# A change to a kernel

A Trainium2 kernel in raw Bass. Each change is traced through the code before it is run; then its result is given, and at the end why.

## The inputs

From the reference program:

~~~python
kernel_name = 'mk_adaln_ffn_d1_seqx_r4_d07a2f'
~~~

The reference program's inputs, by name, type and shape:

~~~text
x: float32 [64, 64, 1024]
cond_512: float32 [64, 128]
L0_cond_weights: float32 [4, 64, 64, 3]
L0_cond_biases: float32 [4, 64]
L0_cond_mod_w: float32 [4, 64, 128]
L0_cond_mod_b: float32 [4, 64]
L0_ffn_W_up: float32 [1024, 1024]
L0_ffn_gate_w: float32 [4, 1024]
L0_ffn_expert_bias: float32 [4]
L0_ffn_lora_A: float32 [4, 8, 1024]
L0_ffn_lora_B: float32 [4, 1024, 8]
~~~

## The kernel

This version passes the check below. Parts that the changes do not touch are left out, as marked.

~~~python
from contextlib import ExitStack
import concourse.bass as bass
from concourse import mybir
F32 = mybir.dt.float32
F32R = mybir.dt.float32r
ALU = mybir.AluOpType
ACT = mybir.ActivationFunctionType
AX_X = mybir.AxisListType.X
P = 128
HI, LO = 0, 1
def adaln_ffn_kernel(
    nc: bass.Bass,
# ... lines 13 to 24 left out
):
    B, C, T = x.shape
    L, _, _, K = conv_w.shape
    D = cond.shape[1]
    E = gate_w.shape[0]
    R = lora_A.shape[1]
    ER = E * R
    PAIRS = B // 2
    S = T // 2
    SB = S // P
    CH = 2 * SB
    GA = E + ER
    NW = GA + T
    SCALE = float(1.0 / (C * K) ** 0.5)
    EPS = 1e-8
# ... lines 40 to 46 stand in the diff
    with ctx:
        def sb(name, shape, dt=F32):
            return ctx.enter_context(nc.sbuf_tensor(name, shape, dt))
        def pb(name):
            return ctx.enter_context(nc.psum_tensor(name, [P, 512], F32))
        def sem(name):
            return ctx.enter_context(nc.semaphore(name))
        ga_nat = sb("ga_nat", [GA, T])
        lb_nat = sb("lb_nat", [P, HB, E, R])
        ebias = sb("ebias", [P, E])
        ident = sb("ident", [P, P])
        smallT = sb("smallT", [P, 2 * L])
        d_all = sb("d_all", [P, L, B])
        s0 = sb("s0", [P, B])
        E1 = sb("E1", [P, B])
        E2 = sb("E2", [P, B])
        E3 = sb("E3", [P, B])
        b0d = sb("b0d", [P, B])
        h_col = sb("h_col", [P, 2, B])
        y_fix = sb("y_fix", [P, 3, B])
        stat = sb("stat", [P, 2, 8, P], F32R)
        t_const = sb("t_const", [P, 4, C])
        condT = sb("condT", [D, B])
        s_all = sb("s_all", [P, L, B])
        var = sb("var", [P, L, B])
        rt_tmp = sb("rt_tmp", [P, L, B])
# ... lines 73 to 75 left out
        stat32 = sb("stat32", [P, 8, P])
        V1n = sb("V1n", [C, M, C])
        v_int = sb("v_int", [P, B])
        w_sq = wT[:, 0:L * C * K // P, :]
        s2 = sb("s2", [P, B])
        s3 = sb("s3", [P, B])
        u_bias = sb("u_bias", [P, B])
        u_bias8 = sb("u_bias8", [P, B])
        v_bias = sb("v_bias", [P, B])
        WT = sb("WT", [P, 2, CH, NW], F32R)
        with ExitStack() as early:
            w_nat = early.enter_context(nc.sbuf_tensor("w_nat", [P, L, C * K], F32))
            modw_nat = early.enter_context(nc.sbuf_tensor("modw_nat", [P, 2, D], F32))
            modwT = early.enter_context(nc.sbuf_tensor("modwT", [D, L, 2, C], F32))
            s_sq = early.enter_context(nc.sbuf_tensor("s_sq", [P, L, B], F32))
        BT = sb("BT", [3 * ER, T], F32R)
        lb3 = sb("lb3", [P, HB, 3, ER], F32R)
        first_w = sb("first_w", [P, E])
        X = sb("X", [P, 2, T + 2])
        XS = sb("XS", [P, 2, 2, 3, S // 2], F32R)
        H = sb("H", [P, 2, 2 * (S + 4)])
        G = sb("G", [P, 2, 2, 3, S // 2 + 2], F32R)
        TT = sb("TT", [P, 2, 2, 4 * C], F32R)
        Q = sb("Q", [P, 2, 5 * C], F32R)
        R32 = sb("R32", [P, 12 * C])
        with ExitStack() as early:
            w2_sum = early.enter_context(nc.sbuf_tensor("w2_sum", [P, L, C], F32))
            w2_sumT = early.enter_context(nc.sbuf_tensor("w2_sumT", [C, L, P], F32))
            w_dup = early.enter_context(nc.sbuf_tensor("w_dup", [P, L * K, 2, C], F32))
            cond_nat = early.enter_context(nc.sbuf_tensor("cond_nat", [C, D], F32))
            small = early.enter_context(nc.sbuf_tensor("small", [2 * L, P], F32))
        RR = sb("RR", [P, 2, 2, 12 * C], F32R)
        mid = sb("mid", [P, S])
        with ExitStack() as edge:
            def tmp(name, shape, dt=F32):
                return edge.enter_context(nc.sbuf_tensor(name, shape, dt))
            x_edge = tmp("x_edge", [C, EDGES, B, 6])
            v_tab = tmp("v_tab", [P, 3, P])
            y_tab = tmp("y_tab", [P, 4, P])
# ... lines 115 to 118 left out
            v_edge = tmp("v_edge", [P, EDGES, 4, B])
        Y = sb("Y", [P, 2, S])
        YT = sb("YT", [P, 2, 2, CH, P], F32R)
        rows = sb("rows", [P, 3, T])
# ... lines 123 to 133 left out
        qB, yB, tB = pb("qB"), pb("yB"), pb("tB")
        fB = [pb("zB"), pb("f1B"), pb("f2B")]
        l_mod = sem("l_mod")
        l_w = sem("l_w")
        l_bias = sem("l_bias")
# ... lines 139 to 141 left out
        l_lb = sem("l_lb")
# ... lines 143 to 156 left out
        var_ready = sem("var_ready")
        root_ready = sem("root_ready")
        l0_tables = sem("l0_tables")
        l0_sum = sem("l0_sum")
        s0_ready = sem("s0_ready")
        scales_ready = sem("scales_ready")
        v1_ready = sem("v1_ready")
        v3_ready = sem("v3_ready")
        act_tables = sem("act_tables")
        stat_hi = sem("stat_hi")
        stat_lo = sem("stat_lo")
# ... lines 168 to 170 left out
        h_col_ready = sem("h_col_ready")
        ue_psum = sem("ue_psum")
        ue_ready = sem("ue_ready")
# ... lines 174 to 179 left out
        wt_psum = sem("wt_psum")
        wt_hi = sem("wt_hi")
        wt_lo = sem("wt_lo")
# ... lines 183 to 195 left out
        z_psum = sem("z_psum")
        z_chain = sem("z_chain")
        zm_ready = sem("zm_ready")
        zt_psum = sem("zt_psum")
# ... lines 200 to 208 stand in the diff
            c0, o0 = CH // 2 * (h % 2), GA + P * (h // 2)
            return WT[:, part, c0:c0 + CH // 2, o0:o0 + P]
        def col(tab, i, a):
            return tab[:, bass.ds(i * 2 + a, 1)]
        x_conv = x.rearrange("(i a) c t -> i c a t", a=2)
        x_rows = x.rearrange("(i a) c t -> i (a c) t", a=2)
        out_rows = out.rearrange("(i a) c t -> i (a c) t", a=2)
        block = ctx.enter_context(nc.Block())
        @block.sync
# ... lines 218 to 229 stand in the diff
            load_x(0)
            sp.dma_start(wup_nat[:, 0, :], W_up[0:P, :]).then_inc(l_wup[0], 16)
            sp.dma_start(x_edge[:, 0, :, :], x[:, :, 0:6].rearrange("b c t -> c b t")).then_inc(l_edge, 16)
            sp.dma_start(x_edge[:, 1, :, :], x[:, :, T - 6:T].rearrange("b c t -> c b t")).then_inc(l_edge, 16)
            for n in range(1, 3):
                sp.dma_start(wup_nat[:, n, :], W_up[P * n:P * n + P, :]).then_inc(l_wup[n], 16)
            sp.dma_start(ebias[:], expert_bias.partition_broadcast(P)).then_inc(l_ga, 16)
            sp.dma_start(ga_nat[0:E, :], gate_w).then_inc(l_ga, 16)
            sp.dma_start(ga_nat[E:GA, :], lora_A.rearrange("e r h -> (e r) h")).then_inc(l_ga, 16)
# ... lines 239 to 245 stand in the diff
                    load_x(1)
            def step(i, par, load=True, xr=True, store=True):
                if load:
                    sp.wait_ge(xs_lo, upto(i + 1, 1))
                    load_x(i + 2)
                if store:
                    sp.wait_ge(added, i * 3)
# ... lines 253 to 259 stand in the diff
                step(k * 2 + 2, 0)
                step(k * 2 + 3, 1)
            step(PAIRS - 2, 0, load=False)
            step(PAIRS - 1, 1, load=False)
            step(PAIRS, 0, load=False, xr=False)
            for par in range(2):
                sp.wait_ge(out_stored[par], 16 * (PAIRS // 2))
        @block.gpsimd
        def _(pool):
# ... lines 269 to 291 left out
            def x_differences(i):
                pool.wait_ge(x_landed, i * 32 + 32)
                for d in range(2):
                    ins = nc.gpsimd.tensor_tensor(X[:, :, 2 * d + 1:T:4], X[:, :, 4 * d:4 * d + T - 3:4], X[:, :, 2:T:4],
                                                  ALU.subtract)
                ins.then_inc(x_diff, 1)
            def h_columns(i, a):
                pool.wait_ge(h_out, upto(i, a))
                nc.gpsimd.tensor_copy(H[:, a, 2:2 * S + 3:2 * S].unsqueeze(2),
                                      h_col[:, :, bass.ds(i * 2 + a, 1)]).then_inc(h_cols, 1)
            def y_columns(i, a):
                pool.wait_ge(y_out, upto(i, a))
                nc.gpsimd.tensor_copy(Y[:, a, 0:S:S - 1].unsqueeze(2),
                                      y_fix[:, 0:2, bass.ds(i * 2 + a, 1)]).then_inc(y_cols, 1)
            def step(i, ahead=True):
                for a in range(2):
                    h_columns(i, a)
                if ahead:
                    x_differences(i + 1)
                for a in range(2):
                    y_columns(i, a)
            pool.wait_ge(pool_zero, 3)
# ... lines 314 to 329 stand in the diff
            with pool.Fori(1, PAIRS - 1) as i:
                step(i)
            step(PAIRS - 1, ahead=False)
        @block.scalar
        def _(act):
# ... lines 335 to 338 left out
            for i in range(L):
# ... lines 340 to 343 left out
            def taps(n):
# ... lines 345 to 347 left out
                nc.scalar.activation(wT[:, 4 * n:4 * n + 4, :], fB[n][:, :].rearrange("p (t o) -> p t o", o=P),
                                     ACT.Copy).then_inc(wT_ready, 1)
# ... lines 350 to 356 left out
            for r0, c0, tab, tap in ((0, 0, 0, 0), (C, 0, 0, 1), (C, C, 0, 0), (0, 0, 1, 2), (0, C, 1, 1), (C, C, 1, 2)):
                ins = nc.scalar.activation(stat32[r0:r0 + C, tab, c0:c0 + C], wT[r0:r0 + C, T0 + tap, c0:c0 + C], ACT.Copy)
            ins.then_inc(l0_tables, 1)
            act.wait_ge(var_ready, 1)
            nc.scalar.activation(rt_tmp[:], var[:], ACT.Sqrt).then_inc(root_ready, 1)
            taps(2)
            act.wait_ge(v1_ready, 1)
            for e in range(2):
                r = slice(C * e, C * e + C)
# ... lines 366 to 374 stand in the diff
                    nc.scalar.activation(t_const[0:C, w, :], V3T[0:C, 5 - 2 * w, :], ACT.Copy)
                    ins = nc.scalar.activation(t_const[C:P, w + 1, :], V3T[C:P, 4 - 2 * w, :], ACT.Copy)
                ins.then_inc(act_tables, 1)
                act.wait_ge(act_tables, 2)
            def edge_tables():
                act.wait_ge(pool_zero, 3)
                for r0, c0, tab, tap in ((0, 0, 0, 1), (0, C, 0, 0), (C, 0, 0, 2), (C, C, 0, 1), (C, 0, 1, 0), (0, C, 2, 2)):
                    nc.scalar.activation(v_tab[r0:r0 + C, tab, c0:c0 + C], wT[r0:r0 + C, T2 + tap, c0:c0 + C], ACT.Copy)
# ... lines 383 to 387 left out
            def split_x(i, a, first=False):
# ... lines 389 to 391 left out
                nc.scalar.activation(XS[:, a, HI, :, :], X[:, a, 1:T + 1].rearrange("p (m g) -> p g m", g=4)[:, 0:3, :],
                                     ACT.Copy, scale=col(s0, i, a)).then_inc(xs_hi, 1)
            def scale_t(i, a, first=False):
                if not first:
                    act.wait_ge(q_psum, upto(i, a) - 2)
                nc.scalar.activation(TT[:, a, HI, :], t_const[:], ACT.Copy, scale=col(E3, i, a)).then_inc(t_hi, 1)
            def h_from_psum(i):
                act.wait_ge(h_psum, i + 1)
                nc.scalar.activation(mid[:], yB[:], ACT.Copy).then_inc(h_mid, 1)
            def q_split(i, a):
                act.wait_ge(q_psum, upto(i, a))
                if not isinstance(i, int) or i or a:
                    act.wait_ge(r_psum, upto(i, a) - 1)
                nc.scalar.activation(Q[:, HI, :], qB[:, 0:5 * C], ACT.Copy, scale=col(E2, i, a)).then_inc(q_hi, 1)
# ... lines 406 to 420 left out
            def r_split(i, a, first=False):
# ... lines 422 to 424 left out
                nc.scalar.activation(RR[:, a, HI, :], R32[:], ACT.Copy).then_inc(r_hi, 1)
            def y_from_psum(i, a):
# ... lines 427 to 429 left out
                nc.scalar.activation(mid[:, 0:S // 2], hB[:, 0:S // 2], ACT.Identity,
                                     scale=d_all[:, 3, bass.ds(i * 2 + a, 1)],
                                     bias=y_fix[:, 2, bass.ds(i * 2 + a, 1)]).then_inc(y_x2, 1)
            def yt_out(i, a, par, wait=True):
# ... lines 434 to 436 left out
                nc.scalar.activation(YT[:, par, HI, :, C * a:C * a + C],
                                     tB[:, :].rearrange("p (c o) -> p c o", o=C), ACT.Copy).then_inc(yt_hi, 1)
            def step(i, par, conv=True, ffn=True, ahead=True, late=False):
                if conv:
                    q_split(i, 0)
                if ffn:
                    yt_out(i - 1, 1, 1 - par, wait=not (isinstance(i, int) and i <= 2))
                if conv:
                    h_from_psum(i)
                    if late:
                        late_bank(0)
# ... lines 448 to 453 stand in the diff
                    h_split(i, 1)
# ... lines 455 to 465 stand in the diff
                    nc.scalar.activation(zT[:], tB[0:3 * ER, 0:P], ACT.Copy).then_inc(zt_ready, 1)
                if conv:
                    if ahead:
# ... lines 469 to 471 left out
                    y_from_psum(i, 1)
                    if ahead:
                        scale_t(i + 1, 1)
# ... lines 475 to 525 stand in the diff
            step(1, 1, late=True)
            with act.Fori(0, (PAIRS - 4) // 2) as k:
                step(k * 2 + 2, 0)
# ... lines 529 to 532 left out
        @block.vector
        def _(dve):
            done = [0]
            def link(ins):
                done[0] += 1
                ins.then_inc(dve_setup, 1)
                dve.wait_ge(dve_setup, done[0])
# ... lines 540 to 548 left out
            nc.vector.tensor_reduce(w2_sum[:, :, :].rearrange("p i c -> p (i c)"),
                                    sq.rearrange("p (n k) -> p n k", k=K), AX_X, ALU.add).then_inc(w2_ready, 1)
# ... lines 551 to 559 left out
            nc.vector.tensor_scalar(s0[:], s_all[:, 0, :], SCALE, None, ALU.mult).then_inc(s0_ready, 1)
# ... lines 561 to 574 left out
            nc.vector.tensor_scalar(var[:], yB[:, 0:L * B].rearrange("p (i b) -> p i b", b=B),
                                    SCALE * SCALE, EPS, ALU.mult, ALU.add).then_inc(var_ready, 1)
            link(blur_1(1))
            link(blur_1(2))
            blur_1(3).then_inc(v1_ready, 1)
            dve.wait_ge(v1_ready, 1)
            dve.wait_ge(var_ready, 1)
            dve.wait_ge(root_ready, 1)
            link(nc.vector.reciprocal(d_all[:], rt_tmp[:]))
            dve.wait_ge(wT_ready, 3)
# ... lines 585 to 606 stand in the diff
            def edge_x():
                dve.wait_ge(l_edge, 32)
                dve.wait_ge(pool_zero, 3)
                for side in range(EDGES):
                    p0 = 1 - side
                    ins = nc.vector.tensor_tensor(xs_edge[:, side, p0:p0 + 6, :],
                                                  x_edge[:, side, :, :].rearrange("p b t -> p t b"),
                                                  over(s0, 6, slice(0, C)), ALU.mult)
                ins.then_inc(xs_edge_ready, 1)
            def edge_h():
                for side in range(EDGES):
# ... lines 618 to 621 left out
                    nc.vector.tensor_tensor(h_edge_s[:, side, p0:p0 + 5, :], h_raw[0:C, side, :, :],
                                            over(E1, 5, slice(0, C)), ALU.mult).then_inc(he_ready, 1)
                nc.vector.tensor_copy(h_col[0:C, 1, :], h_raw[0:C, 1, 4, :])
                nc.vector.tensor_copy(h_col[C:P, 0, :], h_raw[C:P, 0, 0, :]).then_inc(h_col_ready, 1)
            def edge_u():
# ... lines 627 to 634 left out
                nc.vector.tensor_tensor(u_edge[C:P, 1, 3, :], u_edge[C:P, 1, 3, :], u_bias8[C:P, :],
                                        ALU.subtract).then_inc(ue_ready, 1)
            def edge_v():
                dve.wait_ge(ve_psum, 1)
                for side in range(EDGES):
                    p0 = 1 - side
                    v = v_edge[:, side, p0:p0 + 3, :]
                    link(nc.vector.tensor_tensor(v, tB[:, 3 * B * side:3 * B * side + 3 * B].rearrange("p (t b) -> p t b", b=B),
                                                 over(E3, 3), ALU.mult))
                    nc.vector.tensor_tensor(v, v, over(v_bias, 3), ALU.add)
                link(nc.vector.tensor_tensor(v_int[:], tB[:, 6 * B:7 * B], E3[:], ALU.mult))
                nc.vector.tensor_tensor(v_int[:], v_int[:], v_bias[:], ALU.add).then_inc(ve_ready, 1)
# ... lines 647 to 653 stand in the diff
                nc.vector.scalar_tensor_tensor(XS[:, a, LO, :, :],
                                               X[:, a, 1:T + 1].rearrange("p (m g) -> p g m", g=4)[:, 0:3, :], col(s0, i, a),
                                               XS[:, a, HI, :, :].bitcast(F32), ALU.mult, ALU.subtract).then_inc(xs_lo, 1)
            def scale_t(i, a):
                dve.wait_ge(t_hi, upto(i, a))
                nc.vector.scalar_tensor_tensor(TT[:, a, LO, :], t_const[:, :, :].rearrange("p w o -> p (w o)"), col(E3, i, a),
                                               TT[:, a, HI, :].bitcast(F32), ALU.mult, ALU.subtract).then_inc(t_lo, 1)
            def h_from_psum(i, a):
                dve.wait_ge(h_mid, i + 1)
                n = S // 2
                nc.vector.scalar_tensor_tensor(H[:, a, 2:2 * S + 2:2].rearrange("p (m f) -> p f m", f=2),
                                               hrB[:, :, n * a:n * a + n], col(b0d, i, a),
                                               mid[:, n * a:n * a + n].unsqueeze(1).broadcast_to([P, 2, n]),
                                               ALU.add, ALU.add).then_inc(h_out, 1)
            def q_split(i, a):
                dve.wait_ge(q_hi, upto(i, a))
                nc.vector.scalar_tensor_tensor(Q[:, LO, :], qB[:, 0:5 * C], col(E2, i, a),
                                               Q[:, HI, :].bitcast(F32), ALU.mult, ALU.subtract).then_inc(q_lo, 1)
            def h_differences(i, a):
                dve.wait_ge(h_cols, upto(i, a))
                for d in range(2):
                    ins = nc.vector.tensor_tensor(H[:, a, 2 * d + 1:2 * S + 4:4], H[:, a, 4 * d:4 * d + 2 * S + 1:4],
                                                  H[:, a, 2:2 * S + 3:4], ALU.subtract)
                ins.then_inc(h_diff, 1)
# ... lines 678 to 709 left out
            def route(j):
# ... lines 711 to 725 left out
                nc.vector.tensor_copy(zm3[:, 0::2, :], zm[:, :].unsqueeze(1).broadcast_to([P, 2, ER])).then_inc(z_chain, 1)
                dve.wait_ge(z_chain, j * 6 + 6)
                nc.vector.tensor_tensor(zm3[:, 1, :], zm[:], zm3[:, 0, :].bitcast(F32), ALU.subtract).then_inc(zm_ready, 1)
            def add(j, r, par, k, first=False):
# ... lines 730 to 735 left out
                lo = max(n0, GA)
                nc.vector.tensor_tensor(OUT[:, par, lo - GA:n0 + n - GA], fB[r][:, lo - n0:n],
                                        XR[:, lo - GA:n0 + n - GA], ALU.add).then_inc(added, 1)
            def step(i, par, k, conv=True, ffn=True, ahead=True, late=False):
                kf = k - 1 + par
                if conv:
                    q_split(i, 0)
                if ffn:
                    yt_out(i - 1, 1, 1 - par)
                if conv:
                    h_from_psum(i, 0)
                    h_from_psum(i, 1)
                    h_differences(i, 0)
                    h_differences(i, 1)
                    if late:
                        late_bank(0)
# ... lines 752 to 757 stand in the diff
                    h_split(i, 1)
# ... lines 759 to 772 stand in the diff
                        split_x(i + 1, 1)
                    yt_out(i, 0, par)
                if ffn:
                    for r in range(2):
                        add(i - 1, r, 1 - par, kf, first=isinstance(i, int) and i <= 2)
                if conv:
                    y_from_psum(i, 1)
                if ffn:
                    add(i - 1, 2, 1 - par, kf)
                if conv and ahead:
                    scale_t(i + 1, 1)
# ... lines 784 to 838 stand in the diff
            with dve.Fori(0, (PAIRS - 4) // 2) as k:
                step(k * 2 + 3, 1, k + 1)
                step(k * 2 + 4, 0, k + 2)
            step(PAIRS - 1, 1, PAIRS // 2 - 1, ahead=False)
            step(PAIRS, 0, PAIRS // 2, conv=False)
        @block.tensor
        def _(pe):
            pe.wait_ge(ident_ready, 1)
            pe.wait_ge(l_mod, 32)
            pe.transpose(qB[:, 0:B], cond_nat[:], ident[0:C, 0:C])
# ... lines 849 to 855 stand in the diff
                mm = pe.matmul(rB[:, B * i:B * i + B], modwT[:, i, :, :].rearrange("p a c -> p (a c)"), condT[:],
                               start=True, stop=True)
            mm.then_inc(s_psum, 1)
            def taps(n):
                for t in range(4):
                    mm = pe.transpose(fB[n][:, P * t:P * t + P],
                                      w_dup[:, 4 * n + t, :, :].rearrange("p a c -> p (a c)"), ident[:])
                mm.then_inc(wT_psum, 1)
# ... lines 864 to 866 left out
            for i in range(L):
                mm = pe.transpose(hB[0:C, P * i:P * i + P], w2_sum[:, i, :], ident[:])
            mm.then_inc(w2T_psum, 1)
# ... lines 870 to 872 left out
            for i in range(L):
                mm = pe.matmul(yB[:, B * i:B * i + B], w2_sumT[:, i, :], s_sq[0:C, i, :], start=True, stop=True)
            mm.then_inc(d_psum, 1)
            taps(2)
            def edge_h():
                pe.wait_ge(xs_edge_ready, 1)
                pe.wait_ge(h_mid, 1)
                for side in range(EDGES):
                    for k in range(K):
                        mm = pe.matmul((tB, yB)[side][:, 0:5 * B], wT[0:C, k, :], xs_edge[:, side, k:k + 5, :],
                                       start=(k == 0), stop=(k == K - 1))
                    mm.then_inc(he_psum, 1)
            def edge_u():
                for side in range(EDGES):
                    pe.wait_ge(he_ready, side + 1)
                    for k in range(3):
                        mm = pe.matmul((tB, yB)[side][:, 0:4 * B], V1n[:, 2 * k:2 * k + 2, :].rearrange("p a c -> p (a c)"),
                                       h_edge_s[:, side, 2 - k:6 - k, :], start=(k == 0), stop=(k == 2))
                    mm.then_inc(ue_psum, 1)
            def edge_v():
                pe.wait_ge(etab_ready, 1)
                pe.wait_ge(ue_ready, 1)
                for n, at in enumerate((1, 0, 2)):
                    for side in range(EDGES):
                        pe.matmul(tB[:, 3 * B * side:3 * B * side + 3 * B], v_tab[:, n, :], u_edge[:, side, at:at + 3, :],
                                  start=(n == 0 and side == 0), stop=(n == 2), skip_group_check=True)
                    mm = pe.matmul(tB[:, 6 * B:7 * B], v_tab[:, n, :], u_bias[:], start=False, stop=(n == 2),
                                   skip_group_check=True)
                mm.then_inc(ve_psum, 1)
# ... lines 902 to 910 stand in the diff
            FP = 3 * CH
            def conv_h(i, first=False):
                pe.wait_ge(xs_lo, upto(i, 1))
                if not first:
                    pe.wait_ge(y_out, i * 2)
                for dst, tab, g in ((hB, 0, 0), (yB, 7, 1), (rB, 1, 2)):
                    for n, (w, m) in enumerate(PASS):
                        mm = pe.matmul(dst[:, :], stat[:, w, tab, :], XS[:, :, m, g, :], start=(n == 0), stop=(n == 2))
                mm.then_inc(h_psum, 1)
            def make_q(i, a, first=False):
# ... lines 921 to 923 left out
                for n, (w, m) in enumerate(PASS):
                    for t in range(2):
                        mm = pe.matmul(qB[:, C * t:C * t + 4 * C], stat[:, w, 2 + t, :], TT[:, a, m, :],
                                       start=(n == 0 and t == 0), stop=(n == 2), skip_group_check=True)
                mm.then_inc(q_psum, 1)
            def make_r(i, a):
# ... lines 930 to 935 left out
                for n, (w, m) in enumerate(PASS):
                    for t in range(3):
                        mm = pe.matmul(rB[:, C * t:C * t + 5 * C], stat[:, w, 4 + t, :], Q[:, m, :],
                                       start=(n == 0 and t == 0), stop=(n == 2), skip_group_check=True)
                mm.then_inc(r_psum, 1)
            def conv_y(i, a):
                pe.wait_ge(r_lo, upto(i, a))
                pe.wait_ge(h_lo, upto(i, a))
                if a:
                    pe.wait_ge(y_out, upto(i, 0))
                N = S // 2
                for dst, taps, g in ((yB[:, 0:N], (3, 1), 0), (yB[:, N:S], (2, 0), 2), (hB[:, 0:N], (5, 4), 1)):
                    for n, (w, m) in enumerate(PASS):
                        for t in range(2):
                            mm = pe.matmul(dst, RR[:, a, w, P * taps[t]:P * taps[t] + P], G[:, a, m, g, t:t + N],
                                           start=(n == 0 and t == 0 and g != 2), stop=(n == 2 and t == 1),
                                           skip_group_check=(g != 1))
                mm.then_inc(y_psum, 1)
            def turn_y(i, a, first=False, z=True):
# ... lines 955 to 959 left out
                for s in range(SB):
                    mm = pe.transpose(tB[:, P * s:P * s + P], Y[:, a, P * s:P * s + P], ident[:])
                mm.then_inc(yt_psum, 1)
            def ffn(j, r, par, first_product, end, first=False):
                if first_product == 0:
                    if not first:
                        pe.wait_ge(added, j * 3 - (2 - r))
                    pe.wait_ge(yt_lo, upto(j, 1))
                n0, n = REG[r]
                for k in range(first_product, end):
                    c, (w, m) = k // 3, PASS[k % 3]
                    mm = pe.matmul(fB[r][:, 0:n], YT[:, par, w, c, :], WT[:, m, c, n0:n0 + n],
                                   start=(k == 0), stop=(k == FP - 1))
                return mm
# ... lines 974 to 978 left out
            def low_rank(j, r):
                n0, n = REG[r]
                lo = max(n0, GA)
                pe.matmul(fB[r][:, lo - n0:n], zT[:], BT[:, lo - GA:n0 + n - GA], start=False, stop=True,
                          skip_group_check=True).then_inc(f_psum, 1)
            def step(i, par, conv=True, do_ffn=True, first=False):
                ffn_first = isinstance(i, int) and i == 1
                j, q = i - 1, 1 - par
                if conv:
                    make_q(i, 0, first)
                if do_ffn:
                    turn_y(j, 1, z=False)
                if conv:
                    conv_h(i, first)
                if do_ffn:
                    if ffn_first:
# ... lines 995 to 1022 stand in the diff
                    low_rank(j, 1)
                if conv:
                    turn_y(i, 0)
                    conv_y(i, 1)
                if do_ffn:
                    ffn(j, 2, q, FP // 2 + 1, FP, ffn_first)
                    low_rank(j, 2)
            def w_up_bank(h, dst):
                ob = h // 2
                pe.wait_ge(l_wup[ob % 3], 16 * (ob // 3 + 1))
                for t in range(CH // 2):
                    c = CH // 2 * (h % 2) + t
                    t0 = 2 * P * (c // 2) + c % 2
                    mm = pe.transpose(dst[:, P * t:P * t + P], wup_nat[:, ob % 3, t0:t0 + 2 * P - 1:2], ident[:])
# ... lines 1037 to 1083 stand in the diff
            with pe.Fori(0, (PAIRS - 2) // 2) as k:
                step(k * 2 + 2, 0)
                step(k * 2 + 3, 1)
            step(PAIRS, 0, conv=False)
# ... lines 1088 to 1104 left out
~~~

## The check

Each version is built for the chip and then run in the instruction-level simulator with its race detector on. The run must end, and the outputs must be finite and agree with the reference within bounds. A version can fail by a data race, a semaphore race, a deadlock, NaN or inf, wrong values, a read of memory that it has not written, or a refusal by the build. The simulator fills memory that was never written with NaN and refuses most reads of bytes that still belong to an earlier tile.

## Change 1, to the kernel above

~~~diff
--- before.py
+++ after.py
@@ -40,7 +40,7 @@
     BLUR = [0.125, 0.375, 0.375, 0.125]
     M = 6
     HB = T // P
-    REG = [(0, 354), (354, 354), (708, 352)]
+    REG = [(0, GA + 2 * P), (GA + 2 * P, 3 * P), (GA + 5 * P, 3 * P)]
     assert C == 64 and P == 2 * C and T == 1024 and D == P and L == 4 and K == 3 and NW == 1060
     EDGES = 2
     ctx = ExitStack()
@@ -200,9 +200,18 @@
         zt_ready = sem("zt_ready")
         f_psum = sem("f_psum")
         added = sem("added")
-        LATE = 4
-        NW_EARLY = 2 * HB - LATE
-        NB = NW_EARLY + 3
+        GA_BANK = 6
+        LATE = 6
+        NB = 2 * HB - LATE + 3
+        def half_of(n):
+            return n if n < GA_BANK else n - 3
+        def banks_to(block):
+            return 2 * block + 2 + (0 if 2 * block < GA_BANK else 3)
+        def pe_waits_for_bank(pe, n):
+            if n - 3 in (GA_BANK + 1, GA_BANK + 2):
+                pe.wait_ge(wt_hi, n - 2)
+            elif n >= 3:
+                pe.wait_ge(wt_lo, n - 2 - (0 if n - 3 <= GA_BANK else 2))
         def upto(i, a):
             return i * 2 + (a + 1)
         def w_up_place(part, h):
@@ -218,12 +227,12 @@
         def _(sp):
             sp.dma_start(cond_nat[:], cond).then_inc(l_mod, 16)
             sp.dma_start(modw_nat[:], mod_w.rearrange("i c d -> (i c) d").rearrange("(g p) d -> p g d", p=P)).then_inc(l_mod, 16)
+            for n, rows in enumerate((mod_b, conv_b)):
+                sp.dma_start(small[L * n:L * n + L, :].rearrange("i (a c) -> i a c", a=2),
+                             rows.unsqueeze(1).broadcast_to([L, 2, C])).then_inc(l_bias, 16)
             for half in range(2):
                 sp.dma_start(w_nat[C * half:C * half + C, :, :],
                              conv_w.rearrange("i o c k -> o i (c k)")).then_inc(l_w, 16)
-            for n, rows in enumerate((mod_b, conv_b)):
-                for half in range(2):
-                    sp.dma_start(small[L * n:L * n + L, C * half:C * half + C], rows).then_inc(l_bias, 16)
             def load_x(i):
                 sp.dma_start(X[0:C, :, 2:T + 2], x_conv[i]).then_inc(x_landed, 16)
                 sp.dma_start(X[C:P, :, 1:T + 1], x_conv[i]).then_inc(x_landed, 16)
@@ -239,7 +248,7 @@
             for e in range(E):
                 sp.dma_start(lb_nat[:, :, e, :], lora_B[e].rearrange("(g p) r -> p g r", p=P)).then_inc(l_lb, 16)
             for n in range(3, HB):
-                sp.wait_ge(wt_psum, 2 * (n - 2))
+                sp.wait_ge(wt_psum, banks_to(n - 3))
                 sp.dma_start(wup_nat[:, n % 3, :], W_up[P * n:P * n + P, :]).then_inc(l_wup[n % 3], 16)
                 if n == 3:
                     sp.wait_ge(xs_lo, 2)
@@ -253,7 +262,7 @@
                     sp.dma_start(out_rows[i - 1], OUT[:, 1 - par, :]).then_inc(out_stored[1 - par], 16)
                 if xr:
                     sp.dma_start(XR, x_rows[i]).then_inc(xr_landed, 16)
-            sp.wait_ge(wt_psum, NW_EARLY)
+            sp.wait_ge(wt_psum, banks_to(HB - 3))
             step(0, 0, store=False)
             step(1, 1)
             with sp.Fori(0, (PAIRS - 4) // 2) as k:
@@ -314,16 +323,16 @@
             x_differences(0)
             pool.wait_ge(l0_tables, 1)
             nc.gpsimd.tensor_tensor(stat32[:, 7, :], stat32[:, 0, :], stat32[:, 1, :], ALU.add).then_inc(l0_sum, 1)
-            pool.wait_ge(h_col_ready, 1)
-            for a in range(2):
-                h_columns(0, a)
-            x_differences(1)
             pool.wait_ge(l_lb, 64)
             lb = lb_nat[:, :, :, :].rearrange("p g e r -> p g (e r)")
             nc.gpsimd.tensor_copy(lb3[:, :, 0, :], lb)
             nc.gpsimd.tensor_copy(lb3[:, :, 1, :], lb).then_inc(pool_zero, 1)
             pool.wait_ge(pool_zero, 4)
             nc.gpsimd.tensor_tensor(lb3[:, :, 2, :], lb, lb3[:, :, 0, :].bitcast(F32), ALU.subtract).then_inc(lb3_ready, 1)
+            pool.wait_ge(h_col_ready, 1)
+            for a in range(2):
+                h_columns(0, a)
+            x_differences(1)
             pool.wait_ge(edges_ready, 1)
             for a in range(2):
                 y_columns(0, a)
@@ -366,9 +375,6 @@
                 ins = nc.scalar.activation(stat32[r, 4:7, :].rearrange("p t (a c) -> p t a c", a=2),
                                            V1T[r, e::2, :].unsqueeze(2).broadcast_to([C, 3, 2, C]), ACT.Copy)
             ins.then_inc(act_tables, 1)
-            act.wait_ge(act_tables, 1)
-            act.wait_ge(l0_sum, 1)
-            nc.scalar.activation(stat[:, HI, :, :], stat32[:], ACT.Copy).then_inc(stat_hi, 1)
             def t_tables():
                 act.wait_ge(v3_ready, 1)
                 for w in range(3):
@@ -448,6 +454,7 @@
                     h_split(i, 0)
                     if late:
                         late_bank(1)
+                        late_bank(2)
                     r_from_psum(i, 0)
                     q_split(i, 1)
                     r_split(i, 0)
@@ -455,11 +462,13 @@
                     if ahead:
                         scale_t(i + 1, 0)
                     if late:
-                        late_bank(2)
+                        late_bank(3)
                     r_from_psum(i, 1)
+                    if late:
+                        late_bank(4)
                     r_split(i, 1)
                     if late:
-                        late_bank(3)
+                        late_bank(5)
                     y_from_psum(i, 0)
                 if ffn:
                     act.wait_ge(zt_psum, i)
@@ -475,51 +484,54 @@
             def w_bank(n0, n1):
                 for n in range(n0, n1):
                     act.wait_ge(wt_psum, n + 1)
-                    if n < NW_EARLY:
-                        dst, src = w_up_place(HI, n), fB[n % 3][:, :].rearrange("p (c o) -> p c o", o=P)
-                    elif n == NW_EARLY:
+                    if n == GA_BANK:
                         dst, src = WT[:, HI, :, 0:GA], fB[n % 3][:, 0:CH * GA].rearrange("p (c o) -> p c o", o=GA)
+                    elif n in (GA_BANK + 1, GA_BANK + 2):
+                        h0 = 512 * (n - GA_BANK - 1)
+                        dst, src = BT[:, h0:h0 + 512], fB[n % 3][0:3 * ER, :]
                     else:
-                        h0 = 512 * (n - NW_EARLY - 1)
-                        dst, src = BT[:, h0:h0 + 512], fB[n % 3][0:3 * ER, :]
+                        dst, src = w_up_place(HI, half_of(n)), fB[n % 3][:, :].rearrange("p (c o) -> p c o", o=P)
                     nc.scalar.activation(dst, src, ACT.Copy).then_inc(wt_hi, 1)
             def late_bank(m):
                 act.wait_ge(wt_psum, NB + m + 1)
-                nc.scalar.activation(w_up_place(HI, NW_EARLY + m), fB[2][:, :].rearrange("p (c o) -> p c o", o=P),
+                nc.scalar.activation(w_up_place(HI, half_of(NB + m)), fB[2][:, :].rearrange("p (c o) -> p c o", o=P),
                                      ACT.Copy).then_inc(wt_hi, 1)
             act.wait_ge(pool_zero, 3)
+            act.wait_ge(act_tables, 1)
+            act.wait_ge(l0_sum, 1)
+            nc.scalar.activation(stat[:, HI, :, :], stat32[:], ACT.Copy).then_inc(stat_hi, 1)
             act.wait_ge(s0_ready, 1)
             split_x(0, 0, first=True)
             split_x(0, 1, first=True)
-            w_bank(0, 1)
+            w_bank(0, 2)
             t_tables()
             act.wait_ge(scales_ready, 1)
             scale_t(0, 0, first=True)
-            w_bank(1, 3)
+            w_bank(2, 3)
+            scale_t(0, 1, first=True)
+            h_from_psum(0)
+            q_split(0, 0)
             act.wait_ge(wT_ready, 3)
             edge_tables()
-            h_from_psum(0)
-            q_split(0, 0)
-            scale_t(0, 1, first=True)
+            w_bank(3, 5)
             r_from_psum(0, 0)
             q_split(0, 1)
             r_split(0, 0, first=True)
-            w_bank(3, 4)
             h_split(0, 0, first=True)
-            w_bank(4, 5)
+            w_bank(5, 6)
             r_from_psum(0, 1)
             h_split(0, 1, first=True)
             r_split(0, 1, first=True)
-            w_bank(5, 7)
+            w_bank(6, 8)
             split_x(1, 0)
-            w_bank(7, 8)
             scale_t(1, 0)
             w_bank(8, 9)
             act.wait_ge(edges_ready, 1)
             y_from_psum(0, 0)
+            w_bank(9, 10)
             split_x(1, 1)
-            w_bank(9, 11)
             yt_out(0, 0, 0, wait=False)
+            w_bank(10, 11)
             y_from_psum(0, 1)
             scale_t(1, 1)
             w_bank(11, NB)
@@ -585,22 +597,6 @@
             def blur_3(j):
                 return nc.vector.scalar_tensor_tensor(V3T[:, j:j + 3, :], wT[:, 3 * K:4 * K, 0:C], BLUR[j],
                                                       V3T[:, j:j + 3, :], ALU.mult, ALU.add)
-            nc.vector.scalar_tensor_tensor(rt_tmp[:], d_all[:], -0.5, d_all[:], ALU.mult, ALU.mult)
-            link(blur_3(0))
-            nc.vector.tensor_tensor(rt_tmp[:], rt_tmp[:], var[:], ALU.mult)
-            link(blur_3(1))
-            nc.vector.scalar_tensor_tensor(d_all[:], rt_tmp[:], 1.5, d_all[:], ALU.add, ALU.mult)
-            link(blur_3(2))
-            nc.vector.scalar_tensor_tensor(E1[:], d_all[:, 0, :], SCALE, d_all[:, 1, :], ALU.mult, ALU.mult)
-            nc.vector.tensor_tensor(b0d[:], var[:, 0, :], d_all[:, 0, :], ALU.mult)
-            nc.vector.tensor_tensor(E2[:], s2[:], s_all[:, 1, :], ALU.mult)
-            nc.vector.tensor_tensor(E3[:], s3[:], d_all[:, 2, :], ALU.mult)
-            nc.vector.tensor_scalar(u_bias8[:], u_bias[:], BLUR[0], None, ALU.mult)
-            blur_3(3).then_inc(v3_ready, 1)
-            dve.wait_ge(v3_ready, 1)
-            nc.vector.tensor_scalar(b0d[:], b0d[:], smallT[:, L:L + 1], None, ALU.mult).then_inc(scales_ready, 1)
-            dve.wait_ge(stat_hi, 1)
-            nc.vector.tensor_tensor(stat[:, LO, :, :], stat32[:], stat[:, HI, :, :].bitcast(F32), ALU.subtract).then_inc(stat_lo, 1)
             def over(tab, n, rows=slice(0, P)):
                 t = tab[rows, :]
                 return t.unsqueeze(1).broadcast_to([t.shape[0], n, B])
@@ -647,7 +643,7 @@
             def edge_y():
                 dve.wait_ge(ye_psum, 1)
                 d3 = d_all[:, 3, :].unsqueeze(1).broadcast_to([P, 3, B])
-                link(nc.vector.tensor_tensor(y_fix[:], yB[:, 0:3 * B].rearrange("p (t b) -> p t b", b=B), d3, ALU.mult))
+                link(nc.vector.tensor_tensor(y_fix[:], tB[:, 0:3 * B].rearrange("p (t b) -> p t b", b=B), d3, ALU.mult))
                 nc.vector.tensor_scalar(y_fix[:], y_fix[:], smallT[:, L + 3:L + 4], None, ALU.add).then_inc(edges_ready, 1)
             def split_x(i, a):
                 dve.wait_ge(xs_hi, upto(i, a))
@@ -752,6 +748,7 @@
                     h_split(i, 0)
                     if late:
                         late_bank(1)
+                        late_bank(2)
                     r_from_psum(i, 0)
                     q_split(i, 1)
                     r_split(i, 0)
@@ -759,14 +756,16 @@
                     if ahead:
                         scale_t(i + 1, 0)
                     if late:
-                        late_bank(2)
+                        late_bank(3)
                     r_from_psum(i, 1)
+                    if late:
+                        late_bank(4)
                 if ffn:
                     route(i - 1)
                 if conv:
                     r_split(i, 1)
                     if late:
-                        late_bank(3)
+                        late_bank(5)
                     y_from_psum(i, 0)
                     if ahead:
                         split_x(i + 1, 0)
@@ -784,55 +783,73 @@
             def w_bank(n0, n1):
                 for n in range(n0, n1):
                     dve.wait_ge(wt_hi, n + 1)
-                    if n < NW_EARLY:
-                        lo, hi = w_up_place(LO, n), w_up_place(HI, n)
-                        src = fB[n % 3][:, :].rearrange("p (c o) -> p c o", o=P)
-                    else:
+                    if n == GA_BANK:
                         lo, hi = WT[:, LO, :, 0:GA], WT[:, HI, :, 0:GA]
                         src = fB[n % 3][:, 0:CH * GA].rearrange("p (c o) -> p c o", o=GA)
+                    elif n in (GA_BANK + 1, GA_BANK + 2):
+                        continue
+                    else:
+                        lo, hi = w_up_place(LO, half_of(n)), w_up_place(HI, half_of(n))
+                        src = fB[n % 3][:, :].rearrange("p (c o) -> p c o", o=P)
                     nc.vector.tensor_tensor(lo, src, hi.bitcast(F32), ALU.subtract).then_inc(wt_lo, 1)
             def late_bank(m):
                 dve.wait_ge(wt_hi, NB + m + 1)
-                nc.vector.tensor_tensor(w_up_place(LO, NW_EARLY + m), fB[2][:, :].rearrange("p (c o) -> p c o", o=P),
-                                        w_up_place(HI, NW_EARLY + m).bitcast(F32), ALU.subtract).then_inc(wt_lo, 1)
+                nc.vector.tensor_tensor(w_up_place(LO, half_of(NB + m)), fB[2][:, :].rearrange("p (c o) -> p c o", o=P),
+                                        w_up_place(HI, half_of(NB + m)).bitcast(F32), ALU.subtract).then_inc(wt_lo, 1)
+            dve.wait_ge(stat_hi, 1)
+            nc.vector.tensor_tensor(stat[:, LO, :, :], stat32[:], stat[:, HI, :, :].bitcast(F32), ALU.subtract).then_inc(stat_lo, 1)
             split_x(0, 0)
             split_x(0, 1)
+            nc.vector.scalar_tensor_tensor(rt_tmp[:], d_all[:], -0.5, d_all[:], ALU.mult, ALU.mult)
+            link(blur_3(0))
+            nc.vector.tensor_tensor(rt_tmp[:], rt_tmp[:], var[:], ALU.mult)
+            link(blur_3(1))
+            nc.vector.scalar_tensor_tensor(d_all[:], rt_tmp[:], 1.5, d_all[:], ALU.add, ALU.mult)
+            link(blur_3(2))
+            nc.vector.scalar_tensor_tensor(E1[:], d_all[:, 0, :], SCALE, d_all[:, 1, :], ALU.mult, ALU.mult)
+            nc.vector.tensor_tensor(b0d[:], var[:, 0, :], d_all[:, 0, :], ALU.mult)
+            nc.vector.tensor_tensor(E2[:], s2[:], s_all[:, 1, :], ALU.mult)
+            nc.vector.tensor_tensor(E3[:], s3[:], d_all[:, 2, :], ALU.mult)
+            nc.vector.tensor_scalar(u_bias8[:], u_bias[:], BLUR[0], None, ALU.mult)
+            blur_3(3).then_inc(v3_ready, 1)
+            dve.wait_ge(v3_ready, 1)
+            nc.vector.tensor_scalar(b0d[:], b0d[:], smallT[:, L:L + 1], None, ALU.mult).then_inc(scales_ready, 1)
             w_bank(0, 1)
             scale_t(0, 0)
+            w_bank(1, 2)
             edge_x()
-            w_bank(1, 2)
+            w_bank(2, 3)
+            scale_t(0, 1)
             h_from_psum(0, 0)
             h_from_psum(0, 1)
             q_split(0, 0)
-            w_bank(2, 3)
-            scale_t(0, 1)
             edge_h()
+            w_bank(3, 4)
             r_from_psum(0, 0)
             q_split(0, 1)
             h_differences(0, 0)
             r_split(0, 0)
-            h_differences(0, 1)
-            w_bank(3, 4)
+            w_bank(4, 5)
             edge_u()
             h_split(0, 0)
-            w_bank(4, 5)
+            h_differences(0, 1)
+            w_bank(5, 6)
             r_from_psum(0, 1)
+            edge_v()
             h_split(0, 1)
             r_split(0, 1)
-            edge_v()
-            w_bank(5, 7)
+            w_bank(6, 7)
             edge_y()
             split_x(1, 0)
-            w_bank(7, 8)
             scale_t(1, 0)
-            w_bank(8, 9)
             y_from_psum(0, 0, first=True)
+            w_bank(9, 10)
             split_x(1, 1)
-            w_bank(9, 11)
             yt_out(0, 0, 0)
+            w_bank(10, 11)
             y_from_psum(0, 1, first=True)
             scale_t(1, 1)
-            w_bank(11, NW_EARLY + 1)
+            w_bank(11, NB)
             dve.wait_ge(l_ga, 48)
             step(1, 1, 0, late=True)
             step(2, 0, 1)
@@ -849,7 +866,7 @@
             for g in range(2):
                 mm = pe.transpose(qB[:, P + P * g:2 * P + P * g], modw_nat[:, g, :], ident[:])
             mm.then_inc(modT_psum, 1)
-            pe.wait_ge(l_bias, 64)
+            pe.wait_ge(l_bias, 32)
             pe.transpose(tB[:, 0:2 * L], small[:], ident[0:2 * L, 0:2 * L])
             pe.wait_ge(modT_ready, 1)
             for i in range(L):
@@ -902,9 +919,9 @@
             def edge_y():
                 pe.wait_ge(ve_ready, 1)
                 for j in range(4):
-                    pe.matmul(yB[:, 0:2 * B], y_tab[:, j, :], v_edge[:, :, j, :], start=(j == 0), stop=(j == 3),
+                    pe.matmul(tB[:, 0:2 * B], y_tab[:, j, :], v_edge[:, :, j, :], start=(j == 0), stop=(j == 3),
                               skip_group_check=True)
-                    mm = pe.matmul(yB[:, 2 * B:3 * B], y_tab[:, j, :], v_int[:], start=False, stop=(j == 3),
+                    mm = pe.matmul(tB[:, 2 * B:3 * B], y_tab[:, j, :], v_int[:], start=False, stop=(j == 3),
                                    skip_group_check=True)
                 mm.then_inc(ye_psum, 1)
             PASS = ((HI, HI), (HI, LO), (LO, HI))
@@ -995,28 +1012,33 @@
                         pe.wait_ge(wt_hi, NB)
                         pe.wait_ge(wt_lo, NB - 2)
                         late_bank(0)
-                    ffn(j, 0, q, 0, FP, ffn_first).then_inc(z_psum, 1)
+                    ffn(j, 0, q, 0, FP // 2, ffn_first)
                     if ffn_first:
                         late_bank(1)
+                    ffn(j, 0, q, FP // 2, FP).then_inc(z_psum, 1)
+                    if ffn_first:
+                        late_bank(2)
                 if conv:
                     make_r(i, 0)
                     make_q(i, 1)
                 if do_ffn:
                     ffn(j, 1, q, 0, FP // 2, ffn_first)
                     if ffn_first:
-                        late_bank(2)
+                        late_bank(3)
                 if conv:
                     make_r(i, 1)
                 if do_ffn:
+                    if ffn_first:
+                        late_bank(4)
                     ffn(j, 1, q, FP // 2, FP, ffn_first)
                     if ffn_first:
-                        late_bank(3)
+                        late_bank(5)
                 if conv:
                     conv_y(i, 0)
                 if do_ffn:
                     turn_z(j)
                     if ffn_first:
-                        pe.wait_ge(wt_lo, NB + 2)
+                        pe.wait_ge(wt_lo, NB - 2 + LATE)
                     ffn(j, 2, q, 0, FP // 2 + 1, ffn_first)
                     pe.wait_ge(zt_ready, i)
                     low_rank(j, 0)
@@ -1037,47 +1059,47 @@
                 return mm
             def w_bank(n0, n1):
                 for n in range(n0, n1):
-                    if n >= 3:
-                        pe.wait_ge(wt_lo, n - 2)
-                    if n < NW_EARLY:
-                        mm = w_up_bank(n, fB[n % 3])
-                    elif n == NW_EARLY:
+                    pe_waits_for_bank(pe, n)
+                    if n == GA_BANK:
                         pe.wait_ge(l_ga, 48)
                         for c in range(CH):
                             t0 = 2 * P * (c // 2) + c % 2
                             mm = pe.transpose(fB[n % 3][:, GA * c:GA * c + GA], ga_nat[:, t0:t0 + 2 * P - 1:2],
                                               ident[0:GA, 0:GA])
-                    else:
+                    elif n in (GA_BANK + 1, GA_BANK + 2):
                         pe.wait_ge(lb3_ready, 1)
                         for t in range(4):
-                            g = 4 * (n - NW_EARLY - 1) + t
+                            g = 4 * (n - GA_BANK - 1) + t
                             mm = pe.transpose(fB[n % 3][0:3 * ER, P * t:P * t + P],
                                               lb3[:, g, :, :].rearrange("p a z -> p (a z)").bitcast(F32), ident[:])
+                    else:
+                        mm = w_up_bank(half_of(n), fB[n % 3])
                     mm.then_inc(wt_psum, 1)
             def late_bank(m):
                 if m:
                     pe.wait_ge(wt_lo, NB - 2 + m)
-                w_up_bank(NW_EARLY + m, fB[2]).then_inc(wt_psum, 1)
+                w_up_bank(half_of(NB + m), fB[2]).then_inc(wt_psum, 1)
             pe.wait_ge(wT_ready, 3)
             w_bank(0, 3)
             pe.wait_ge(stat_lo, 1)
             conv_h(0, True)
             make_q(0, 0, True)
             edge_h()
+            w_bank(3, 5)
             make_r(0, 0)
             make_q(0, 1)
-            w_bank(3, 5)
             edge_u()
+            w_bank(5, 6)
             make_r(0, 1)
-            w_bank(5, 6)
             edge_v()
             w_bank(6, 8)
+            pe.wait_ge(ue_ready, 1)
+            conv_y(0, 0)
             edge_y()
-            w_bank(8, 9)
+            w_bank(8, 10)
             pe.wait_ge(edges_ready, 1)
-            conv_y(0, 0)
-            w_bank(9, 11)
             turn_y(0, 0, True, z=False)
+            w_bank(10, 11)
             conv_y(0, 1)
             w_bank(11, NB)
             step(1, 1)
~~~

### Trace

1. Hunks in order.
 - REG becomes (0,292), (292,384), (676,384), since GA=NW-T=36.
 - LATE is 6, NB is 13 and GA_BANK is 6. `half_of`, `banks_to` and `pe_waits_for_bank` are new.
 - SP: two bias DMAs into `small`; waits use `banks_to`.
 - Pool: the `lb3` block moves ahead of the `h_col_ready` wait.
 - ACT: the `stat` HI split moves later; bank schedule and late banks are reordered.
 - DVE: the `d_all`/blur_3 block and `stat` LO move; edge_y reads tB.
 - PE: `l_bias` 32, edge_y into tB, conv_y(0,0) before edge_y behind `ue_ready`, r=0 ffn split at 12, new bank order.

2. REG: 292+384+384=1060=NW, each at most 512 fp32 columns. r=0 needs W_up blocks 0-1 (halves 0-3), r=1 blocks 2-4 (halves 4-9), r=2 blocks 5-7 (halves 10-15). Banks 0-5 carry halves 0-5, banks 9-12 halves 6-9, late banks 13-18 halves 10-15. The late waits of step 1 cover r=2 alone: `pe.wait_ge(wt_lo, NB - 2 + LATE)` asks for 17.

3. wt_lo count: banks 0-6 give 7, banks 7 and 8 `continue`, bank 9 gives 8, bank 12 gives 11, late m gives 12+m. Reuse of fB[n%3]:
 - n=3 waits for 1, n=9 for 7 (bank 6).
 - n=10 and n=11 wait for wt_hi 8 and 9, because only ACT reads BT banks.
 - n=12 waits for wt_lo 8 (bank 9).
 - late_bank(m) waits for 11+m, which is the previous late bank.
 All match the last reader.

4. SP: block 0 frees at wt_psum 2, block 2 at 6, block 3 (banks 9,10) at 11, block 4 (banks 11,12) at 13. The wait before step(0,0) is banks_to(5)=15, met by late_bank(1), the second half of block 5. Could that starve step 1? Before late_bank(1), PE needs x(1), loaded under n==3, and W_up block 5, loaded under n==5. Pool serves `h_columns(1, a)` before `x_differences(2)`, so h_differences(1) proceeds. XR and OUT are defined in omitted lines. If XR is slot 2, block 5 is finished by 15.

5. Bias load: destination viewed as [4,2,64], source [4,2,64] with step 0 on the middle dim; two DMAs give 32. A repeated source is legal. Both increments must have landed, so one semaphore suffices.

6. Startup order as a deadlock question.
 - PE banks 0-2 precede the stat_lo wait. ACT makes stat_hi from act_tables and l0_sum, then split_x; DVE makes stat_lo, split_x and the scales. ACT's t_tables waits for v3_ready, which DVE reaches without ACT bank work.
 - PE banks 3,4 precede make_r(0,0); ACT and DVE free banks 0,1 earlier.
 - PE banks 6,7 need wt_lo 4 and 5 and lb3_ready, and Pool now makes lb3 without h_col_ready.
 - PE edge_y precedes bank 9, whose wt_lo 7 comes from DVE `w_bank(6, 7)` before DVE edge_y. Bank 12 needs DVE bank 9, before split_x(1,1).
 No cycle appears.

7. Late order in step 1. DVE late 1 and 2 precede r_from_psum(1,0), and PE late 1 and 2 precede make_r(1,0). Late 3 sits before make_r(1,1) on PE and before r_from_psum(1,1) on DVE. PE late 4 follows make_r(1,1); PE late 5 needs wt_lo 16, DVE late 4. route(0) needs z_psum, already issued. The order is consistent.

8. PSUM: conv_y(0,0) overwrites yB, last read by DVE edge_u, closed by `pe.wait_ge(ue_ready, 1)`. edge_y writes tB after ve_ready, when DVE edge_v has read it; turn_y(0,0) follows the edges_ready wait. The split r=0 ffn keeps start at k=0 and stop at k=23; late banks write only fB[2].

9. DVE move: E1-E3, b0d and u_bias8 are made before scale_t(0,0), and `scales_ready` still gates ACT. `link` order is issue order. split_x(0) needs only s0.

10. The Pool move takes lb3 out from behind `pool.wait_ge(h_col_ready, 1)`. Who owned those bytes? The first `early` stack holds w_nat (4·192·4=3072 B), modw_nat (1024), modwT (2048), s_sq (16·B bytes). When it closes, allocation restarts there: BT takes 4096 B and lb3 (8·3·32·4=3072 B) takes 4096-7168. modwT sits at 4096-6144 and s_sq starts at 6144. lb3 therefore lies over modwT and the start of s_sq.

11. Readers of those bytes are PE's s matmuls (modwT) and d matmuls, `s_sq[0:C, i, :]`. Before the change, h_col_ready followed PE edge_h, well after both in PE order. Pool's remaining waits are pool_zero, x_landed, l0_tables and l_lb. The printed SP loads of lb_nat have no wait on PE.

12. Does l0_tables close it? ACT copies `wT[..., T0 + tap, ...]`, which needs early tap banks. The s matmuls precede taps on PE, and MATMULs complete in program order, so modwT is covered. The d matmuls come later, just before taps(2). ACT's wait for var_ready, the first printed evidence that d_psum was consumed, comes after `ins.then_inc(l0_tables, 1)`, and taps(2) comes later still. Lines 350-356 and the first Pool lines are omitted; no printed line orders the d matmuls before the lb3 copies. The DMA latency of lb_nat makes the overlap unlikely in time, but that is no ordering. The Trainium skill's architecture page says engines run independently and meet only through semaphores.

13. Other effects of the move: the fourth pool_zero increment follows Pool's own wait for 3, so waits for 3 stay sound. BT is written by ACT at banks 7,8, after wT_ready and much PE work, so its w_nat overlay is covered.

14. Weighing: counts, bank reuse and queue orders all close. The one open access is Pool's lb3 write over s_sq, which lost the h_col_ready wait while PE's d matmuls still read it. A race report on SBUF is the forecast; an omitted wait on ACT or Pool could still close it, in which case the version passes.

Verdict before the run: it fails with a data race (chance of passing: 46 in 100).

### Result

The version failed with a data race.

~~~text
RaceCondition: Single-core race (core 0)
WRITE(lb3) without proper synchronization with prior op READ(s_sq) which is PE instruction #22, but this WRITE is only synchronized with PE instructions through #20.
Prior Instruction I-1617 :  PE Matmult out=[dt.float32@yB_set+64:[[512, 128], [1, 64]]] in=[dt.float32@s_sq_set+64:[[256, 64], [1, 64]], dt.float32@w2_sumT_set+128:[[512, 64], [1, 128]]] start_tensor_calc=True stop_tensor_calc=True tile_size=(64, 128) tile_position=(0, 0) 
Current Instruction I-203 :  PL TensorCopy wait:S[l_lb]>=64 out=[dt.float32r@lb3_set:[[768, 128], [96, 8], [1, 32]]] in=[dt.float32@lb_nat_set:[[256, 128], [1, 256]]] 
~~~

## Trying a fix

Steps 10 to 12 found it: Pool's first `lb3` copy, waiting on `l_lb`, overwrites `s_sq` while the d matmul, PE #22, is ordered only through #20. The moved Pool block needs a wait beyond those matmuls; `var_ready` follows their `yB` result and DVE's earlier work.

~~~diff
--- before.py
+++ after.py
@@ -324,4 +324,5 @@
             pool.wait_ge(l0_tables, 1)
             nc.gpsimd.tensor_tensor(stat32[:, 7, :], stat32[:, 0, :], stat32[:, 1, :], ALU.add).then_inc(l0_sum, 1)
+            pool.wait_ge(var_ready, 1)
             pool.wait_ge(l_lb, 64)
             lb = lb_nat[:, :, :, :].rearrange("p g e r -> p g (e r)")
~~~

DVE computes `var` from the d matmuls' output, likely behind a left-out wait on `d_psum`, so `var_ready` orders the `s_sq` reads before all three `lb3` writes. Pool has already issued `l0_sum`, and nothing printed before `var_ready` needs `lb3`, so no cycle appears. The count is the one ACT already waits for. The remaining risk is a second race in the reordered startup, perhaps through a view defined in left-out lines. Chance of passing: 77 in 100.

The patched version passed the check.

The run confirms that the added wait removes the reported race and that the reordered startup ends with correct values in the simulator; the patched version was not run on a chip. The wait cures the fault and keeps the `lb3` block ahead of `h_col_ready`. It gives up overlap of the `lb3` copies with the work up to `var_ready`. A wait on `d_psum`, incremented at the last d matmul, is a narrower place. DVE's wait on `d_psum` would stand in left-out lines; the evidence that `var_ready` follows those matmuls is that the race report is gone. In the message it is the `lb3` write that is ordered only through PE #20, which leaves the read in PE #22 unordered against it.

## Why change 1 failed

An engine may overwrite bytes that another engine reads only after a semaphore chain from the last of those reads, or from a later compute instruction or drain of the reading engine. The rule comes from the message and from the Trainium skill's architecture overview: engines meet only through semaphores. Before the change, `pool.wait_ge(h_col_ready, 1)` protected these bytes, since it follows PE's `edge_h`, later than the d matmuls. A chip could read overwritten `s_sq` and get wrong `var`; how likely that is was not measured.

The trace in hindsight. Steps 10 to 12 decided it. One phrase in step 10 falls short: "the start of s_sq". With B = 64, `s_sq` is 1024 bytes, 6144 to 7168, and `lb3` ends at 7168, so it covers all of it.

The first result settles the doubt in steps 12 and 14: no left-out line on Pool or ACT closes the gap. Step 4's remark on `XR` and step 12's timing remark rested on left-out lines or a guess. The pass of the patched version supports, for the simulator only, the deadlock and bank-reuse checks.

To carry over. When a block that writes a tensor moves ahead of a wait, work out which earlier-scoped tensors occupied its bytes, and check that the remaining waits reach the last access, read or write, of each one by another engine. A wait that covers one reader (`modwT`) may stop short of the next (`s_sq`).
